# A change to a kernel

A Trainium2 kernel in Tile. Each change is traced through the code before it is run; then its result is given, and at the end why.

## The inputs

From the reference program:

~~~python
kernel_name = 'mk_gnn_preln_d2_gnn_r8_076e07'
~~~

The reference program's inputs, by name, type and shape:

~~~text
x: float32 [6250, 256]
src: int32 [100000]
dst: int32 [100000]
edge_type_6: int32 [100000]
node_type_3: int32 [6250]
L0_gnn_Wk: float32 [3, 256, 256]
L0_gnn_bk: float32 [3, 256]
L0_gnn_Wq: float32 [3, 256, 256]
L0_gnn_bq: float32 [3, 256]
L0_gnn_Wv: float32 [3, 256, 256]
L0_gnn_bv: float32 [3, 256]
L0_gnn_Wa: float32 [3, 256, 256]
L0_gnn_ba: float32 [3, 256]
L0_gnn_rel_pri: float32 [6, 4]
L0_gnn_rel_att: float32 [6, 4, 64, 64]
L0_gnn_rel_msg: float32 [6, 4, 64, 64]
L0_gnn_skip: float32 [3]
L0_gnn_ln_g: float32 [3, 256]
L0_gnn_ln_b: float32 [3, 256]
L1_gnn_W: float32 [256, 256]
L1_gnn_att_src: float32 [4, 64]
L1_gnn_att_dst: float32 [4, 64]
L1_gnn_bias: float32 [256]
L1_gnn_gamma: float32 [256]
L1_gnn_beta: float32 [256]
~~~

## The kernel

This version passes the check below. Parts that the changes do not touch are left out, as marked.

~~~python
from contextlib import ExitStack
import concourse.bass as bass
import concourse.tile as tile
from concourse import mybir
from concourse._compat import with_exitstack
from concourse.masks import make_identity
F32 = mybir.dt.float32
I32 = mybir.dt.int32
BF16 = mybir.dt.bfloat16
AF = mybir.ActivationFunctionType
OP = mybir.AluOpType
AX = mybir.AxisListType
PSUM = bass.MemoryType.PSUM
DRAM = bass.MemoryType.DRAM
P = 128
# ... lines 16 to 48 left out
):
    nc = tc.nc
    N, D = x.shape
    E = src.shape[0]
    T = Wk.shape[0]
    R, H = rel_pri.shape
    DK = D // H
# ... lines 56 to 59 left out
    NJ = 7
    WHOLE = E // (P * P)
    REST = E - WHOLE * P * P
    G = 32
    NT = NJ * P
# ... lines 65 to 68 left out
    assert D == 256 and H == 4 and DK == 64 and R < 7 and N < 8191 - BN
    assert WHOLE + 1 == NJ and NB <= 50 and REST <= 14 * P and NT % G == 0 and TC <= P and SL * SC == EL
    assert E + NB * (2 * P - 1) <= EL
    DENSE = -(-(E + NB * P) // (P * G))
    pers = ctx.enter_context(tc.tile_pool(name="pers", bufs=1))
    dram = ctx.enter_context(tc.tile_pool(name="dram", bufs=1, space=DRAM))
# ... lines 75 to 79 left out
    wprev0_d = dram.tile([1, NT], F32, name="wprev0_d")
    wnext0_d = dram.tile([1, NT], F32, name="wnext0_d")
# ... lines 82 to 86 left out
    XW = DK + 1
    xw_d = dram.tile([N, H * XW], F32, name="xw_d")
    AV = D + 2
    def dap(t, offset, ap):
        a = t[:, :]
        return bass.AP(tensor=a.tensor, offset=a.offset + offset, ap=ap)
# ... lines 93 to 142 left out
    C = G
# ... lines 144 to 146 left out
    with ExitStack() as st:
        scores = st.enter_context(tc.tile_pool(name="scorep", bufs=1))
        sbig = st.enter_context(tc.tile_pool(name="sbig", bufs=1))
        swork = st.enter_context(tc.tile_pool(name="swork", bufs=2))
# ... lines 151 to 201 left out
        for i, b in enumerate((bk, bv)):
# ... lines 203 to 210 left out
        ra_s = nconst.tile([P, FC, R, DK], F32, name="ra_s")
        rm_s = nconst.tile([P, FC, R, DK], F32, name="rm_s")
        pri = nconst.tile([P, R, H], F32, name="pri")
        nc.sync.dma_start(pri.rearrange("p r h -> p (r h)"), bcast(rel_pri, R * H))
        for h in range(H):
            rows = slice((h % 2) * DK, (h % 2 + 1) * DK)
# ... lines 217 to 302 left out
        nc.vector.tensor_tensor(
            at_block[:, 0],
            ifree[:, None, 1 : SB + 1].to_broadcast([P, NX, SB]),
            pblock_f[:, :, None].to_broadcast([P, NX, SB]),
            op=OP.is_equal,
        )
        nc.vector.tensor_tensor(
            at_block[:, 1], at_block[:, 0], ifree[:, :NX, None].to_broadcast([P, NX, SB]), op=OP.mult
# ... lines 311 to 314 left out
        for j in range(0, NX, 7):
            n = min(7, NX - j)
            nc.vector.tensor_tensor(
                at_row[:, j : j + n],
                ifree[:, None, :].to_broadcast([P, n, P]),
                prow_f[:, j : j + n, None].to_broadcast([P, n, P]),
# ... lines 321 to 343 left out
        nc.gpsimd.tensor_scalar(pri, pri, 1.0 / float(DK) ** 0.5, None, op0=OP.mult)
        for h in range(H):
            rows = slice((h % 2) * DK, (h % 2 + 1) * DK)
            nc.gpsimd.tensor_tensor(
                ra_s[rows, h // 2], ra_s[rows, h // 2], pri[rows, :, h : h + 1].to_broadcast([DK, R, DK]), op=OP.mult
# ... lines 349 to 363 left out
        def kind_of(b, engine):
            if (engine, b) not in kinds:
                n = min(8, SB - b)
                _, ks = nc.values_load_multi_w_load_instructions(
# ... lines 368 to 373 left out
                kinds.update({(engine, b + i): k for i, k in enumerate(ks)})
# ... lines 375 to 458 left out
        def relate(b, part):
# ... lines 460 to 463 left out
            ps = ps_r.tile([P, 2, 512], F32, name="rps")[:, :, : R * DK].rearrange("p a (r e) -> p a r e", r=R)
            for a in range(2):
                rows = slice(a * DK, (a + 1) * DK)
# ... lines 467 to 497 left out
        for n in (3, 3, 0, 0, 0, 0, 1, 1, 4, 4, 4):
            for _ in range(5):
                next(nodes)
# ... lines 501 to 504 left out
        def sort_edges():
# ... lines 506 to 562 left out
            def in_cols(o, a, d):
                if d <= P // 2:
                    pairs, alone, n = [], None, NT
                elif d <= P:
                    pairs, alone, n = [], (NT - P, NT), NT - P
                elif d == 2 * P:
                    pairs, alone, n = [(4 * P, NT - 2 * P)], (NT - 2 * P, 6 * P), 4 * P
                else:
                    pairs, alone, n = [(0, NT - 4 * P)], (NT - 4 * P, 4 * P), 0
# ... lines 572 to 576 left out
                if alone:
                    nc.vector.tensor_copy(o[:, alone[0] : alone[1]], a[:, alone[0] : alone[1]])
# ... lines 579 to 583 left out
            first = swork.tile([P, P], I32, name="sign_r", bufs=1)
            nc.vector.tensor_scalar(first, place, 2, None, op0=OP.bitwise_xor)
            nc.vector.tensor_scalar(first, first, 1, 31, op0=OP.logical_shift_right, op1=OP.logical_shift_left)
            nc.vector.tensor_tensor(word, word, first[:, None, :].to_broadcast([P, NJ, P]), op=OP.bitwise_xor)
            now = 0
            yield 8
            for k in range(1, 8):
# ... lines 591 to 593 left out
                if k < 7:
                    word = B[now].bitcast(I32)
                    m = sign(gray, k, [P, P], "sign_r")
                    nc.vector.tensor_tensor(word, word, m[:, None, :].to_broadcast([P, NJ, P]), op=OP.bitwise_xor)
# ... lines 598 to 656 left out
            def store(d, o, t):
                nc.sync.dma_start(dap(d, o, [[P, P], [P * P, NJ], [1, P]]), t)
# ... lines 659 to 662 left out
            for i, g in enumerate((1, 1 - P, -1, P - 1)):
# ... lines 664 to 679 left out
            for k, v in enumerate((key_f, dlh)):
# ... lines 681 to 683 left out
            after = sbig.tile([P, 2, NJ], F32, name="after")
# ... lines 685 to 692 left out
            for k, (d, wp_d, wn_d) in enumerate(((prev0_d, wprev0_d, wnext0_d), (prev_d, wprev_d, wnext_d))):
# ... lines 694 to 702 left out
                whole = sbig.tile([P, 3, NJ], F32, name="whole%d" % k)
                nc.vector.tensor_reduce(whole[:, 0, :], flag[:, :, 1:], AX.X, OP.min)
                nc.vector.tensor_tensor(whole[:, 1, :], whole[:, 0, :], flag[:, :, 0], op=OP.min)
                nc.vector.tensor_tensor(whole[:, 2, :], whole[:, 0, :], after[:, k, :], op=OP.min)
                for i, wd in ((1, wp_d), (2, wn_d)):
                    nc.sync.dma_start(dap(wd, 0, [[1, P], [P, NJ]]), whole[:, i, :])
# ... lines 709 to 718 left out
            for i, p in enumerate((0, P - 1, P - 1)):
                nc.tensor.matmul(
                    ends_ps[:, i, :], ident[:, p : p + 1].to_broadcast([P, P]), ends_in[:, i, :], start=True, stop=True
# ... lines 722 to 742 left out
            nc.vector.tensor_tensor(
                of_chunk, of_chunk, ends[:, 1, :, None].to_broadcast([P, NC, C]), op=OP.not_equal
# ... lines 745 to 748 left out
        for cost in sort_edges():
            due += cost * RATE
            while done < due:
                part = next(nodes, None)
# ... lines 753 to 770 left out
        for i, a in enumerate((ln_g, ln_b, ba)):
            nc.sync.dma_start(norm_s[:, i, :], a)
        for _ in nodes:
            pass
# ... lines 775 to 780 left out
        alpha = share
        nc.vector.memset(alpha, 0.0)
        nc.vector.tensor_scalar(kind_at, nt_c, 0.0, None, op0=OP.max)
        nc.vector.tensor_scalar(norm_s[:, 2, :], norm_s[:, 2, :], skT, None, op0=OP.mult)
        nc.sync.dma_start(norm_d, norm_s.rearrange("t i d -> t (i d)"))
        for t in range(T):
            one = swork.tile([P, NB], F32, name="one")
            nc.vector.tensor_scalar(one, nt_c, float(t), None, op0=OP.is_equal)
            nc.vector.scalar_tensor_tensor(alpha, one, sk[:, t : t + 1], alpha, op0=OP.mult, op1=OP.add)
        nc.vector.tensor_scalar(nalpha, alpha, -1.0, 1.0, op0=OP.mult, op1=OP.add)
        nc.vector.memset(QA[:, :, D:], 0.0)
    def load_queries():
        QG = 7
        for b in range(0, NB - 1, QG):
            for o, e in pieces(BN):
                (nc.sync, nc.scalar)[b // QG % 2].dma_start(
                    QA[o + 1 : e + 1, b + 1 : b + QG + 1, :D],
                    by_block(hq_d, slice(b * BN, (b + QG) * BN))[o:e, :, D:],
                )
        nc.sync.dma_start(QA[1 : LAST + 1, NB, :D], hq_d[(NB - 1) * BN : N, D:])
    def node_by_edge(pool, c, dtype=F32):
        a = pool.tile([P, G, P], BF16, name="nbe")
        nc.sync.dma_start(a.rearrange("p g e -> p (g e)"), dap(row_d, c * G * P, [[0, P], [1, G * P]]))
        o = a if dtype == BF16 else pool.tile([P, G, P], dtype, name="nbe_oh")
        nc.vector.tensor_scalar(o, a, ipart, None, op0=OP.is_equal)
        return o
    def has_edges(c):
        _, (v,) = nc.values_load_multi_w_load_instructions(
            filled[0:1, c : c + 1],
            min_val=0,
            max_val=1,
            skip_runtime_bounds_check_because="filled is 0 or 1",
        )
        return v
    def gather(to, table, index):
        nc.gpsimd.indirect_dma_start(
            out=to, out_offset=None, in_=table[:, :], in_offset=bass.IndirectOffsetOnAxis(ap=index, axis=0)
        )
    with ExitStack() as st:
        GT = 4
        NL, L = 12, 6
        cst = st.enter_context(tc.tile_pool(name="a0k", bufs=1))
        cp = st.enter_context(tc.tile_pool(name="a0c", bufs=1))
        op = st.enter_context(tc.tile_pool(name="a0o", bufs=2))
        wp = st.enter_context(tc.tile_pool(name="a0w", bufs=2))
        pq = st.enter_context(tc.tile_pool(name="a0q", bufs=2, space=PSUM))
        pt = st.enter_context(tc.tile_pool(name="a0t", bufs=3, space=PSUM))
        pp = st.enter_context(tc.tile_pool(name="a0p", bufs=3, space=PSUM))
        ring = cst.tile([P, NL, L + 1, D], F32, name="ring")
        def slot(t):
            return L - 1 - (t // NL) % L
        gathered, scored, used, limit = [0], [0], [0], [DENSE * C]
        def gather_more():
            while gathered[0] < limit[0]:
                t = gathered[0]
                if t - NL >= scored[0] or t - NL * (L - 1) >= used[0]:
                    return
                gather(
                    ring[:, t % NL, slot(t) : slot(t) + 2, :].rearrange("p a d -> p (a d)"), kv_d, idx[:, t, 0:1]
                )
                gathered[0] += 1
        def ordered(ins, mine, others):
            tc.declare_no_dep(ins.ins, group=others, reason="the TensorE reads q before it makes the sums")
            tc.add_to_no_dep_group(mine, ins.ins)
        top_row = cst.tile([P, 1], F32, name="top_row")
        keep = cst.tile([P, 1], F32, name="keep")
        nc.vector.tensor_scalar(top_row, ipart, 0.0, None, op0=OP.is_equal)
        nc.vector.tensor_scalar(keep, top_row, -1.0, 1.0, op0=OP.mult, op1=OP.add)
        run_m = cst.tile([1, 2, H, C], F32, name="run_m")
        run_s = cst.tile([1, 2, H, C], F32, name="run_s")
        whole = cst.tile([1, 2, H, C], F32, name="whole")
        nc.vector.memset(run_m, -BIG)
        nc.vector.memset(whole, -BIG)
        nc.vector.memset(run_s, 0.0)
        wend_m = cst.tile([1, NC], F32, name="wend_m")
        nc.sync.dma_start(wend_m, dap(wprev0_d, C - 1, [[0, 1], [C, NC]]))
        wend_s = cst.tile([1, NC], F32, name="wend_s")
        nc.scalar.activation(wend_s, wend_m, AF.Exp)
        def flat(v, back):
            v = v.rearrange("p h t -> p (h t)")
# ... lines 861 to 878 stand in the diff
                oh = []
                for i in range(0, 8, GT):
                    near = op.tile([P, GT, P], BF16, name="near")
                    nc.sync.dma_start(
                        near.rearrange("p g e -> p (g e)"), dap(row_d, (t0 + i) * P, [[0, P], [1, GT * P]])
                    )
                    oh.append(op.tile([P, GT, P], F32, name="nbe"))
                    nc.vector.tensor_scalar(oh[-1], near, ipart, None, op0=OP.is_equal)
                if t0 == 0:
                    load_queries()
                _, bs = nc.values_load_multi_w_load_instructions(
                    blk[0:1, t0 // 2 : t0 // 2 + 4],
                    engines=[mybir.EngineType.PE],
                    min_val=0,
                    max_val=NB - 1,
                    skip_runtime_bounds_check_because="blk is at most NB - 1",
                )
                for j in range(0, 8, 2):
                    t = t0 + j
                    qe = pq.tile([P, 2, D], F32, name="qe")
                    for i in range(2):
                        ordered(
                            nc.tensor.matmul(
                                qe[:, i, :],
                                oh[j // GT][:, j % GT + i, :],
                                QA[:, 1:, :D][:, bass.ds(bs[j // 2], 1), :].rearrange("p a d -> p (a d)"),
                                start=True,
                                stop=True,
                            ),
                            "q",
                            "sums",
                        )
                    pr = wp.tile([P, 2, H, DK], F32, name="pr")
                    lane = t % NL
                    nc.vector.tensor_tensor(
                        pr.rearrange("p t h e -> p t (h e)"), ring[:, lane : lane + 2, slot(t), :], qe, op=OP.mult
                    )
                    nc.vector.tensor_reduce(
                        att[:, :, k + j : k + j + 2].rearrange("p h t -> p t h"), pr, AX.X, OP.add
                    )
# ... lines 919 to 924 stand in the diff
            a = cp.tile([P, P], F32, name="a")
            nc.scalar.copy(a, x)
            yield
            def scans(a, flags, whole, run, op0, op1, init, late):
                rev = lambda v, back: v[:, ::-1] if back else v
                one = [cp.tile([P, P], F32, name="one%d" % i) for i in range(2)]
                for i in range(2):
                    nc.vector.tensor_tensor_scan(rev(one[i], i), rev(flags[:, i, :], i), rev(a, i), init, op0, op1)
                yield
                ps = pt.tile([1, 2, H, C], F32, name="turn")
                for i in range(2):
                    nc.tensor.transpose(
                        ps[:, i].rearrange("p h t -> p (h t)"), one[i][:, 0:1] if i else one[i][:, P - 1 : P], ident
                    )
                late()
                yield
                for i in range(2):
                    nc.scalar.copy(run[:, i, :, 1 - i : C - i], ps[:, i, :, i : C - 1 + i])
                last = cp.tile([1, H], F32, name="last")
                nc.scalar.copy(last, ps[:, 0, :, C - 1])
                yield
                into = cp.tile([1, 2, H, C], F32, name="into")
                for i in range(2):
                    nc.vector.tensor_tensor_scan(
                        flat(into[:, i], i), flat(whole[:, i], i), flat(run[:, i], i), init, op0, op1
                    )
                yield
                cps = pt.tile([P, 2], F32, name="turn")
                for i in range(2):
                    nc.tensor.transpose(
                        cps[:, i : i + 1], into[:, i].rearrange("p h t -> p (h t)"), ident[0:1, 0:1]
                    )
                end = cp.tile([1, H], F32, name="end" + op0.name, bufs=2)
                wend = (wend_m if op0 == OP.add else wend_s)[:, c : c + 1]
                nc.vector.scalar_tensor_tensor(end, into[:, 0, :, C - 1], wend, last, op0=op0, op1=op1)
                yield
                col = cp.tile([P, 2], F32, name="col")
                nc.scalar.copy(col, cps)
                yield
                both = [cp.tile([P, P], F32, name="both%d" % i) for i in range(2)]
                for i in range(2):
                    nc.vector.tensor_tensor_scan(
                        rev(both[i], i), rev(flags[:, i, :], i), rev(a, i), col[:, i : i + 1], op0, op1
                    )
                return both, end
            def hand_on_maximum():
                if c:
                    nc.vector.tensor_copy(run_m[:, 0, :, 0], before["max"])
            before = dict(res)
            both, top = yield from scans(a, keeps, whole, run_m, OP.add, OP.max, -BIG, hand_on_maximum)
            m = cp.tile([P, P], F32, name="m")
            nc.vector.tensor_max(m, both[0], both[1])
            nc.vector.tensor_scalar(m, m, -FINITE, FINITE, op0=OP.max, op1=OP.min)
            ex = cp.tile([P, P], F32, name="ex")
# ... lines 979 to 984 stand in the diff
                nc.tensor.transpose(mps.rearrange("p h t -> p (h t)"), m[:, 0:1], ident)
                yield
                carry = cp.tile([1, H], F32, name="carry")
                nc.vector.tensor_tensor(carry, before["max"], mps[:, :, 0], op=OP.subtract)
                nc.scalar.activation(carry, carry, AF.Exp, scale=cont[0:1, c : c + 1])
            def hand_on_sum():
                if c:
                    nc.vector.tensor_tensor(carry, carry, before["sum"], op=OP.mult)
                    nc.vector.tensor_copy(run_s[:, 0, :, 0], carry)
            yield
            both, total = yield from scans(ex, keeps_s, whole_s, run_s, OP.mult, OP.add, 0.0, hand_on_sum)
            den = cp.tile([P, P], F32, name="den")
            nc.vector.tensor_sub(den, both[1], ex)
            nc.vector.tensor_add(den, den, both[0])
            w = cp.tile([P, P], F32, name="w")
            nc.vector.reciprocal(w, den)
            if c:
                dps = pt.tile([1, H, C], F32, name="turn")
                nc.tensor.transpose(dps.rearrange("p h t -> p (h t)"), w[:, 0:1], ident)
            yield
            nc.vector.tensor_mul(w, w, ex)
            yield
            x = pt.tile([P, P], F32, name="turn")
            nc.tensor.transpose(x, w, ident)
            if c:
                nc.vector.tensor_tensor(carry, carry, dps[:, :, 0], op=OP.mult)
                nc.vector.tensor_scalar(carry, carry, 1.0, cont[0:1, c : c + 1], op0=OP.subtract, op1=OP.mult)
            yield
            wt = cp.tile([P, H, C], F32, name="wt", bufs=2)
            nc.scalar.copy(wt, x.rearrange("p (h t) -> p h t", h=H))
            res["max"], res["sum"], res["w"] = top, total, wt
            if c:
                fps = pt.tile([P, H], F32, name="turn")
                nc.tensor.matmul(fps, ones[0:1, :], carry, start=True, stop=True)
                factor = cp.tile([P, H], F32, name="factor", bufs=2)
                nc.scalar.activation(factor, fps, AF.Identity, bias=ones[:, 0:1])
                res["factor"] = factor
        state = {"hot": None, "regs": {}}
        def one_hots(t):
            o = wp.tile([P, GT, P], F32, name="ebn")
            nc.vector.tensor_tensor(
                o,
                ifree[:, None, :].to_broadcast([P, GT, P]),
                dl0[:, t : t + GT, None].to_broadcast([P, GT, P]),
# ... lines 1029 to 1035 stand in the diff
                t = c * C + j
                if j % GT == 0:
                    wvs[j // GT] = wp.tile([P, GT, AV], F32, name="wrows")
# ... lines 1039 to 1049 stand in the diff
                ordered(
                    nc.vector.scalar_tensor_tensor(a, a, same[:, t : t + 1], sums.pop(j), op0=OP.mult, op1=OP.add),
                    "sums",
                    "q",
                )
                del state["regs"][t]
            weigh(0)
            weigh(1)
            hot[0] = one_hots(c * C)
            if c:
                t = c * C // 2 - 1
                _, (at,) = nc.values_load_multi_w_load_instructions(
                    blk[0:1, t : t + 1],
                    engines=[mybir.EngineType.PE, mybir.EngineType.DVE],
                    min_val=0,
                    max_val=NB - 1,
                    skip_runtime_bounds_check_because="blk is at most NB - 1",
                )
                move = wp.tile([P, P], F32, name="move", bufs=1)
                nc.vector.tensor_scalar(
                    move, ifree, target[:, c : c + 1], top_row, op0=OP.is_equal, op1=OP.mult
                )
                a = QA[:, bass.ds(at, 1), :].rearrange("p a d -> p (a d)")
                ps = pp.tile([P, AV], F32, name="aps")
                nc.tensor.matmul(ps, move, a, start=True, stop=True)
                yield
                moved = wp.tile([P, AV], F32, name="moved", bufs=1)
                nc.vector.tensor_tensor(
                    moved[:, :D].rearrange("p (h e) -> p h e", h=H),
                    ps[:, :D].rearrange("p (h e) -> p h e", h=H),
                    factor[:, :, None].to_broadcast([P, H, DK]),
                    op=OP.mult,
                )
                nc.scalar.copy(moved[:, D:], ps[:, D:])
                ordered(
                    nc.vector.scalar_tensor_tensor(a, a, keep, moved, op0=OP.mult, op1=OP.add), "sums", "q"
                )
                yield
            for j in range(C):
                t = c * C + j
                if j % 8 == 0:
                    _, bs = nc.values_load_multi_w_load_instructions(
                        blk[0:1, t // 2 : t // 2 + 4],
                        engines=[mybir.EngineType.DVE],
                        min_val=0,
                        max_val=NB - 1,
                        skip_runtime_bounds_check_because="blk is at most NB - 1",
                    )
                    for i in range(4):
                        state["regs"][t + 2 * i] = bs[i]
                if j + 2 < C:
                    weigh(j + 2)
                if j % GT == 2 and j + 2 < C:
                    hot[j // GT + 1] = one_hots(t + 2)
                if j % 2 == 0:
                    sums[j] = pp.tile([P, AV], F32, name="aps")
                nc.tensor.matmul(
                    sums[j - j % 2],
                    hot[j // GT][:, j % GT, :],
                    wvs[j // GT][:, j % GT, :],
                    start=(j % 2 == 0),
                    stop=(j % 2 == 1),
                )
                if j % 8 in (2, 4, 6):
                    add(j - 2)
                if j % 8 == 7:
                    add(j - 1)
# ... lines 1117 to 1142 stand in the diff
    nc.vector.tensor_scalar(has, acc0[:, :, D + 1], 0.0, None, op0=OP.is_gt)
    nc.vector.tensor_scalar(nhas, acc0[:, :, D + 1], 0.0, None, op0=OP.is_equal)
    nc.vector.tensor_scalar(rnrel, acc0[:, :, D], 1.0, None, op0=OP.max)
    nc.vector.reciprocal(rnrel, rnrel)
    nc.vector.tensor_mul(rnrel, rnrel, has)
    nc.vector.tensor_mul(share, share, rnrel)
    with ExitStack() as st:
        cst = st.enter_context(tc.tile_pool(name="e0c", bufs=1))
        wk = st.enter_context(tc.tile_pool(name="e0w", bufs=3))
        pp = st.enter_context(tc.tile_pool(name="e0p", bufs=2, space=PSUM))
        wa_s = load_w(cst, Wa, "wa_s")
        gw_s = cst.tile([P, FC, D], F32, name="gw_s")
        nc.scalar.dma_start(gw_s, gW.rearrange("(c p) o -> p c o", p=P))
        asd = cst.tile([P, 2, D], F32, name="asd")
        nc.scalar.dma_start(asd[:, 0, :], bcast(att_src, D))
        nc.scalar.dma_start(asd[:, 1, :], bcast(att_dst, D))
        gwx = cst.tile([P, FC, H * XW + H], F32, name="gwx")
        by_head = gwx[:, :, : H * XW].rearrange("p c (h e) -> p c h e", h=H)
        for c in range(FC):
            nc.scalar.copy(by_head[:, c, :, :DK], gw_s[:, c, :].rearrange("p (h e) -> p h e", h=H))
            pr = wk.tile([P, 2, H, DK], F32, name="pr")
            nc.vector.tensor_tensor(
                pr.rearrange("p i h e -> p i (h e)"), gw_s[:, c, None, :].to_broadcast([P, 2, D]), asd, op=OP.mult
            )
            nc.vector.tensor_reduce(by_head[:, c, :, DK], pr[:, 0], AX.X, OP.add)
            nc.vector.tensor_reduce(gwx[:, c, H * XW :], pr[:, 1], AX.X, OP.add)
        a_sd = cst.tile([P, NB, 2, H], F32, name="a_sd")
        AHEAD = 3
        XB = AHEAD + 3
        xbuf = cst.tile([P, XB, D], F32, name="xbuf")
        hbuf = cst.tile([P, XB, D], F32, name="hbuf")
        tbuf = cst.tile([P, XB, P], I32, name="tbuf")
        nbuf = cst.tile([P, XB, 3, D], F32, name="nbuf")
        nc.gpsimd.memset(xbuf, 0.0)
        nc.gpsimd.memset(hbuf, 0.0)
        nc.gpsimd.memset(tbuf, -1)
        live = {}
        def fetch_rows(b):
            i = b % XB
            n = rows_of(b)
            nc.sync.dma_start(
                tbuf[:, i, 1 : n + 1],
                bass.AP(tensor=node_type.tensor, offset=node_type.offset + b * BN, ap=[[0, P], [1, n]]),
            )
            load_rows(hbuf[:, i, :], hq_d[:, :D], b)
            load_rows(xbuf[:, i, :], x, b)
            gather(nbuf[:, i].rearrange("p i d -> p (i d)"), norm_d, kind_at[:, b : b + 1])
        def turn_sums(b):
            ps = live["sums", b] = pp.tile([P, FC, P], F32, name="sums_ps")
            for c in range(FC):
                nc.tensor.transpose(ps[:, c, :], acc0[:, b, c * P : (c + 1) * P], ident)
        def masks(b):
            ps = live.pop(("sums", b))
            m = live["tm", b] = wk.tile([P, T, FC, P], F32, name="tm")
            nt = tbuf[:, b % XB, :]
            for t in range(T):
                nc.vector.scalar_tensor_tensor(
                    m[:, t], nt[:, None, :].to_broadcast([P, FC, P]), float(t), ps, op0=OP.is_equal, op1=OP.mult
                )
        def products(b):
            m = live.pop(("tm", b))
            tr = live["tr", b] = pp.tile([P, D], F32, name="tr_ps")
            for t in range(T):
                for c in range(FC):
                    nc.tensor.matmul(
                        tr, m[:, t, c, :], wa_s[:, t, c, :],
                        start=(t == 0 and c == 0), stop=(t == T - 1 and c == FC - 1),
                    )
        def skips(b):
            i = b % XB
            o = live["o", b] = wk.tile([P, D], F32, name="o")
            nc.vector.scalar_tensor_tensor(
                o, hbuf[:, i, :], nalpha[:, b : b + 1], nbuf[:, i, 2, :], op0=OP.mult, op1=OP.add
            )
        def added(b):
            i = b % XB
            xh = live["xh", b] = wk.tile([P, D], F32, name="xh")
            nc.scalar.activation(xh, hbuf[:, i, :], AF.Copy, scale=nhas[:, b : b + 1])
            nc.gpsimd.tensor_tensor(xh, xh, xbuf[:, i, :], op=OP.add)
        def spread(a, tag):
# ... lines 1223 to 1266 left out
        def rows_of_next(b):
# ... lines 1268 to 1274 left out
            nc.scalar.copy(a_sd[:, b, 0, :], xw[:, :, DK])
# ... lines 1276 to 1304 left out
    AW = DK + 2
# ... lines 1306 to 1308 left out
    with ExitStack() as st:
        GT = 4
        GC = C // GT
        DEEP = 2 * GC + 3
        cst = st.enter_context(tc.tile_pool(name="b1k", bufs=1))
        cp = st.enter_context(tc.tile_pool(name="b1c", bufs=1))
# ... lines 1315 to 1325 left out
        for i, (p, sign) in enumerate(((0, -1.0), (P - 1, 1.0))):
# ... lines 1327 to 1342 left out
        whole = cst.tile([1, 2, H, C], F32, name="whole")
        nc.vector.memset(run, -BIG)
        nc.vector.memset(whole, -BIG)
        wend = cst.tile([1, NC], F32, name="wend")
        nc.sync.dma_start(wend, dap(wprev_d, C - 1, [[0, 1], [C, NC]]))
        groups, fetched, ads, asrs, res = {}, {}, {}, {}, {}
        limit = [DENSE * GC]
        def gather_group(i):
            if i >= limit[0]:
# ... lines 1352 to 1355 left out
        def fetch(c):
            if c >= limit[0] // GC:
                return
            keeps = cp.tile([P, 2, P], F32, name="keeps", bufs=2)
            for i in range(2):
                for h in range(H):
                    nc.sync.dma_start(
                        keeps[h * C : (h + 1) * C, i, :], dap(prev_d, c * C * P + i, [[P, C], [1, P]])
                    )
            halves = []
            for k in range(0, C, C // 2):
                near = op.tile([P, C // 2, P], BF16, name="near")
                nc.sync.dma_start(
                    near.rearrange("p g e -> p (g e)"), dap(row_d, (c * C + k) * P, [[0, P], [1, C // 2 * P]])
                )
                halves.append(near)
            fetched[c] = keeps, halves
        def fetch_ends(c):
            for i, wd in enumerate((wprev_d, wnext_d)):
                nc.sync.dma_start(whole[:, i, :, 1 - i : C - i], dap(wd, c * C + i, [[0, 1], [0, H], [1, C - 1]]))
        def source_scores(c, g):
            if c >= limit[0] // GC:
                return
            if g == 0:
                asrs[c] = cp.tile([P, H, C], F32, name="asr", bufs=2)
            nc.scalar.copy(
                asrs[c][:, :, g * GT : (g + 1) * GT], groups[c * GC + g][:, :, :, DK].rearrange("p t h -> p h t")
            )
        def destination_scores(c):
            ps = pa.tile([P, 2, 512], F32, name="ad")
            half = ps[:, :, : C // 2 * 6 * H].rearrange("p a (t w) -> p a t w", w=6 * H)
            for k, near in enumerate(fetched[c][1]):
                nc.vector.tensor_scalar(near, near, ipart, None, op0=OP.is_equal)
                yield
                for j in range(C // 2):
                    t = c * C + k * C // 2 + j
                    if j % 8 == 0:
                        _, bs = nc.values_load_multi_w_load_instructions(
# ... lines 1394 to 1408 left out
            ad3 = cp.tile([P, C, 3, 2 * H], F32, name="ad3")
            nc.scalar.copy(ad3.rearrange("p (a t) s w -> p a t (s w)", a=2), half)
            yield
            ad = cp.tile([P, C, 2 * H], F32, name="ad", bufs=2)
# ... lines 1413 to 1415 left out
        def chain(c):
            keeps, asr, ad = fetched.pop(c)[0], asrs.pop(c), ads.pop(c)
# ... lines 1418 to 1420 left out
            e = cp.tile([P, H, C], F32, name="e")
            nc.vector.tensor_add(e, asr, ad[:, :H, :])
            nc.vector.scalar_tensor_tensor(e, e, 0.2, e, op0=OP.mult, op1=OP.max)
            top = cp.tile([P, H, C], F32, name="top")
# ... lines 1425 to 1429 left out
            a = cp.tile([P, P], F32, name="a")
            nc.scalar.copy(a, x)
            yield
            one = [cp.tile([P, P], F32, name="one%d" % i) for i in range(2)]
            for i in range(2):
                nc.vector.tensor_tensor_scan(rev(one[i], i), rev(keeps[:, i, :], i), rev(a, i), -BIG, OP.add, OP.max)
            if c:
                nc.vector.tensor_copy(run[:, 0, :, 0], res["end"])
# ... lines 1438 to 1444 left out
            last = cp.tile([1, H], F32, name="last")
            nc.scalar.copy(last, ps[:, 0, :, C - 1])
            yield
            into = cp.tile([1, 2, H, C], F32, name="into")
            for i in range(2):
                nc.vector.tensor_tensor_scan(
                    rev(flat(into[:, i]), i), rev(flat(whole[:, i]), i), rev(flat(run[:, i]), i), -BIG, OP.add, OP.max
                )
            if c + 1 < limit[0] // GC:
# ... lines 1454 to 1458 left out
            res["end"] = cp.tile([1, H], F32, name="end", bufs=2)
            nc.vector.scalar_tensor_tensor(
                res["end"], into[:, 0, :, C - 1], wend[:, c : c + 1], last, op0=OP.add, op1=OP.max
            )
            yield
            col = cp.tile([P, 2], F32, name="col")
            nc.scalar.copy(col, cps)
            yield
            for i in range(2):
                nc.vector.tensor_tensor_scan(
                    rev(one[i], i), rev(keeps[:, i, :], i), rev(a, i), col[:, i : i + 1], OP.add, OP.max
# ... lines 1470 to 1475 left out
            m = cp.tile([P, H, C], F32, name="m", bufs=2)
            nc.scalar.copy(m, x.rearrange("p (h t) -> p h t", h=H))
            yield
            ex = cp.tile([P, 2, H, C], F32, name="ex", bufs=2)
# ... lines 1480 to 1482 left out
            if c:
                ps = pt.tile([P, H], F32, name="turn")
                nc.tensor.matmul(ps, sel[:, 1, :], res["m"][:, :, C - 1], start=True, stop=False)
                nc.tensor.matmul(ps, sel[:, 0, :], m[:, :, 0], start=False, stop=True)
                yield
                scale = cp.tile([P, H], F32, name="scale", bufs=2)
                nc.vector.tensor_scalar(scale, ps, goes_on[:, c : c + 1], None, op0=OP.mult)
            nc.scalar.activation(ex, ex, AF.Exp)
            ex_p = side[:, 1 + c % 2, :].rearrange("p (h t) -> p h t", h=H)
            nc.scalar.copy(ex_p, ex[:, 0])
            res["m"] = m
            yield
            if c:
                nc.scalar.activation(scale, scale, AF.Exp)
            ends = cp.tile([P, C, H, 2], F32, name="ends", bufs=2)
            by_tile = ex.rearrange("p i h t -> p i t h")
            nc.vector.tensor_tensor(
                ends[:, :, :, 1], by_tile[:, 1], start[:, tiles, 1:2].to_broadcast([P, C, H]), op=OP.mult
            )
            nc.vector.tensor_add(ends[:, :, :, 0], ends[:, :, :, 1], by_tile[:, 0])
            res[c] = ex, ends, scale, ex_p
        ready, sums, regs = {}, {}, {}
        def prepare(i, part):
            if i >= limit[0]:
                return
            c, g = i // GC, i % GC
            ex, ends, _, ex_p = res[c]
            rows = groups[i]
            mine = slice(g * GT, (g + 1) * GT)
            HA = H // 2
            if part == 0:
                ready[i] = wp.tile([P, GT, H, AW], F32, name="wrows"), wp.tile([P, GT, P], F32, name="ebn")
                nc.scalar.copy(ready[i][0][:, :, :, DK:], ends[:, mine])
            wv, oh = ready[i]
            for h in range(HA):
                nc.scalar.activation(
                    wv[:, part, h, :DK],
                    rows[:, part, h, :DK],
# ... lines 1521 to 1523 left out
            if part == 1:
                nc.vector.tensor_tensor(
                    wv[:, :, HA:, :DK],
                    rows[:, :, HA:, :DK],
                    ex_p[:, HA:, mine].rearrange("p h t -> p t h")[:, :, :, None].to_broadcast([P, GT, H - HA, DK]),
                    op=OP.mult,
                )
            if part == 2:
                nc.vector.tensor_tensor(
                    oh,
                    ifree_p[:, None, :].to_broadcast([P, GT, P]),
                    dl[:, i * GT : (i + 1) * GT, None].to_broadcast([P, GT, P]),
# ... lines 1536 to 1540 left out
        def multiply(t):
            if t % 8 == 0:
                _, bs = nc.values_load_multi_w_load_instructions(
# ... lines 1544 to 1551 left out
            wv, oh = ready[t // GT]
            if t % 2 == 0:
                sums[t] = pp.tile([P, H * AW], F32, name="aps")
            nc.tensor.matmul(
                sums[t - t % 2],
                oh[:, t % GT, :],
                wv[:, t % GT].rearrange("p h e -> p (h e)"),
# ... lines 1559 to 1561 left out
        def add(t):
# ... lines 1563 to 1565 left out
            if t % C == 0 and t:
                scale = res[t // C][2]
                nc.vector.tensor_tensor(a, a, scale[:, :, None].to_broadcast([P, H, AW]), op=OP.mult)
            nc.vector.tensor_tensor(a, a, sums.pop(t).rearrange("p (h e) -> p h e", h=H), op=OP.add)
        with tc.manual_schedule():
# ... lines 1571 to 1574 left out
            for _ in destination_scores(0):
                pass
# ... lines 1577 to 1580 left out
            for _ in chain(0):
                next(soon, None)
            for _ in soon:
                pass
# ... lines 1585 to 1589 left out
            for c in range(DENSE):
                ahead = chain(c + 1) if c + 1 < DENSE else iter(())
                soon = destination_scores(c + 2) if c + 2 < DENSE else iter(())
                for j in range(C):
                    t = c * C + j
                    i = t // GT
                    if c and j in (3, 7):
                        source_scores(c + 1, GC - 2 + j // 4)
                        if j == 7:
                            next(ahead, None)
                    elif j > 7 or c == 0:
                        next(ahead, None)
                    next(soon, None)
                    multiply(t)
                    add(t - 2)
                    if j + GT == C:
                        for _ in ahead:
                            pass
# ... lines 1608 to 1610 left out
                for _ in soon:
                    pass
                fetch(c + 3)
            add(DENSE * C - 2)
        for c in range(DENSE, NC):
            with tc.If(has_edges(c) > 0):
                limit[0] += GC
# ... lines 1618 to 1622 left out
                for _ in destination_scores(c):
                    pass
                for _ in chain(c):
                    pass
# ... lines 1627 to 1633 left out
    with ExitStack() as st:
        cst = st.enter_context(tc.tile_pool(name="e1c", bufs=1))
# ... lines 1636 to 1645 left out
        for o, i in ((es, DK + 1), (den, DK)):
            nc.vector.tensor_tensor(
                o, acc1[:, :, :, i], nhas[:, :, None].to_broadcast([P, NB, H]), op=OP.add
# ... lines 1649 to 1651 left out
        for i, a in enumerate((g_bias, gamma, beta)):
# ... lines 1653 to 1655 left out
        for g, (b, n) in enumerate(groups):
            xs = xbuf[:, g % XB]
            full = n if b + n < NB else n - 1
            if b:
                nc.sync.dma_start(
                    xs[:, :full].rearrange("p b h e -> p b (h e)"),
                    dap(xw_d, (b * BN - 1) * H * XW, [[H * XW, P], [BN * H * XW, full], [1, H * XW]]),
# ... lines 1663 to 1673 left out
            xw = wk.tile([P, GB, H, DK], F32, name="xw")
            xv = xw[:, :n]
            nc.vector.tensor_tensor(
                xv, xs[:, :n, :, :DK], es[:, b : b + n, :, None].to_broadcast([P, n, H, DK]), op=OP.mult
            )
            nc.vector.tensor_tensor(xv, xv, acc1[:, b : b + n, :, :DK], op=OP.add)
            nc.vector.tensor_tensor(xv, xv, den[:, b : b + n, :, None].to_broadcast([P, n, H, DK]), op=OP.mult)
# ... lines 1681 to 1729 left out
        for o in range(0, N, GN * P):
            w = min(GN * P, N - o)
            r = wk.tile([P, GN, D], F32, name="r")
            whole = w // P
            rest = w - whole * P
            if whole:
                nc.sync.dma_start(r[:, :whole, :], r_d[o : o + whole * P, :].rearrange("(b p) d -> p b d", p=P))
            if rest:
                nc.sync.dma_start(r[:rest, whole, :], r_d[o + whole * P : o + w, :])
            low = wk.tile([P, FC, GN * P], F32, name="low")
            high = wk.tile([P, FC, GN * P], F32, name="high")
            for t, f in ((low, AF.Exp), (high, AF.Relu)):
# ... lines 1742 to 1765 left out
            if whole:
                nc.sync.dma_start(out[o : o + whole * P, :].rearrange("(b p) d -> p b d", p=P), y[:, :whole, :])
            if rest:
                nc.sync.dma_start(out[o + whole * P : o + w, :], y[:rest, whole, :])
# ... lines 1770 to 1776 left out
def kernel(**inputs):
# ... lines 1778 to 1788 left out
    for i, (shape, dtype) in enumerate(_OUTS):
# ... lines 1790 to 1796 left out
~~~

## The check

Each version is built for the chip and then run in the instruction-level simulator with its race detector on. The run must end, and the outputs must be finite and agree with the reference within bounds. A version can fail by a data race, a semaphore race, a deadlock, NaN or inf, wrong values, a read of memory that it has not written, or a refusal by the build. The simulator fills memory that was never written with NaN and refuses most reads of bytes that still belong to an earlier tile. Tile gives a tile its slot at its first write; tiles of one tag take their slots in the order in which the code first writes them, while other ready work may be reordered; a deadlock over slots is found when the kernel is built.

## Change 1, to the kernel above

~~~diff
--- before.py
+++ after.py
@@ -861,18 +861,11 @@
             return v[:, ::-1] if back else v
         def chain(c, res):
             keeps = cp.tile([P, 2, P], F32, name="keeps", bufs=2)
-            for i, wd in enumerate((wprev0_d, wnext0_d)):
+            for i in range(2):
                 for h in range(H):
                     nc.sync.dma_start(
                         keeps[h * C : (h + 1) * C, i, :], dap(prev0_d, c * C * P + i, [[P, C], [1, P]])
                     )
-                nc.sync.dma_start(
-                    whole[:, i, :, 1 - i : C - i], dap(wd, c * C + i, [[0, 1], [0, H], [1, C - 1]])
-                )
-            keeps_s = cp.tile([P, 2, P], F32, name="keeps_s")
-            nc.scalar.activation(keeps_s, keeps, AF.Exp)
-            whole_s = cp.tile([1, 2, H, C], F32, name="whole_s")
-            nc.scalar.activation(whole_s, whole, AF.Exp)
             att = cp.tile([P, H, C], F32, name="att", bufs=2)
             for k in range(0, C, 8):
                 t0 = c * C + k
@@ -919,6 +912,10 @@
                     scored[0] = t + 2
                     gather_more()
                     yield
+            for i, wd in enumerate((wprev0_d, wnext0_d)):
+                nc.sync.dma_start(
+                    whole[:, i, :, 1 - i : C - i], dap(wd, c * C + i, [[0, 1], [0, H], [1, C - 1]])
+                )
             x = pt.tile([P, P], F32, name="turn")
             nc.tensor.transpose(x, att.rearrange("p h t -> p (h t)"), ident)
             yield
@@ -979,6 +976,10 @@
             nc.vector.tensor_sub(ex, a, m)
             yield
             nc.scalar.activation(ex, ex, AF.Exp)
+            keeps_s = cp.tile([P, 2, P], F32, name="keeps_s")
+            nc.scalar.activation(keeps_s, keeps, AF.Exp)
+            whole_s = cp.tile([1, 2, H, C], F32, name="whole_s")
+            nc.scalar.activation(whole_s, whole, AF.Exp)
             carry = None
             if c:
                 mps = pt.tile([1, H, C], F32, name="turn")
@@ -1029,7 +1030,7 @@
                 op=OP.is_equal,
             )
             return o
-        def bulk(c, w, factor):
+        def bulk(c, w, factor, alone=False):
             wvs, sums = {}, {}
             hot = {}
             def weigh(j):
@@ -1039,11 +1040,23 @@
                     nc.scalar.copy(wvs[j // GT][:, :, D:], start[:, t : t + GT, :])
                 wv = wvs[j // GT]
                 v = ring[:, t % NL, slot(t) + 1, :]
-                for h in range(H):
+                HA = H // 2 if alone else H
+                for h in range(HA):
                     cols = slice(h * DK, (h + 1) * DK)
                     nc.scalar.activation(wv[:, j % GT, cols], v[:, cols], AF.Copy, scale=w[:, h, j : j + 1])
-                used[0] = t + 1
-                gather_more()
+                if alone and j % 2:
+                    lane = t % NL - 1
+                    nc.vector.tensor_tensor(
+                        wv[:, j % GT - 1 : j % GT + 1, HA * DK : D].rearrange("p t (h e) -> p t h e", e=DK),
+                        ring[:, lane : lane + 2, slot(t) + 1, HA * DK :].rearrange("p t (h e) -> p t h e", e=DK),
+                        w[:, HA:, j - 1 : j + 1]
+                        .rearrange("p h t -> p t h")[:, :, :, None]
+                        .to_broadcast([P, 2, H - HA, DK]),
+                        op=OP.mult,
+                    )
+                if not alone or j % 2:
+                    used[0] = t + 1
+                    gather_more()
             def add(j):
                 t = c * C + j
                 a = QA[:, bass.ds(state["regs"][t], 1), :].rearrange("p a d -> p (a d)")
@@ -1117,26 +1130,35 @@
                 yield
         res = {}
         gather_more()
-        for _ in chain(0, res):
-            pass
+        HEAD = C // 2 - 2
+        first, ahead = chain(0, res), chain(1, res)
+        for _ in range(C // 2):
+            next(first)
+        for k, _ in enumerate(first):
+            if k < HEAD:
+                next(ahead)
         for c in range(DENSE):
-            todo = bulk(c, res["w"], res.get("factor"))
-            ahead = chain(c + 1, res) if c + 1 < DENSE else iter(())
+            todo = bulk(c, res["w"], res.get("factor"), c == DENSE - 1)
+            later = chain(c + 2, res) if c + 2 < DENSE else iter(())
+            early = 0
             for k in range(C // 2):
                 next(ahead, None)
                 if k in (1, 3) or k % 2 and k > 4:
                     next(todo, None)
             for _ in todo:
-                next(ahead, None)
+                if next(ahead, "none") == "none" and early < HEAD and gathered[0] - scored[0] >= NL - 2:
+                    next(later, None)
+                    early += 1; print("early",c,early,gathered,scored,used)
             for _ in ahead:
                 pass
+            ahead = later
         for c in range(DENSE, NC):
             with tc.If(has_edges(c) > 0):
                 limit[0] += C
                 gather_more()
                 for _ in chain(c, res):
                     pass
-                for _ in bulk(c, res["w"], res["factor"]):
+                for _ in bulk(c, res["w"], res["factor"], True):
                     pass
     acc0 = QA[:, :NB, :]
     adst = pers.tile([P, NB, 3, 2 * H], BF16, name="adst")
~~~

### Trace

1. The hunks, in order.
 - chain start: the `whole` loads and the `keeps_s`/`whole_s` exponentials are removed; `keeps` (bufs=2) is still loaded there.
 - After the score loop: the two `whole` DMAs reappear.
 - After `activation(ex, ex, AF.Exp)`: `keeps_s` and `whole_s` reappear.
 - `bulk`: gains `alone`; `weigh` splits the heads between ScalarE and VectorE, and `used[0]` advances only on odd j in that mode.
 - Driver: `HEAD = C // 2 - 2`; chain(1) is started during chain(0); chain(c+2) is started during bulk(c) under a guard; a `print` is added.
 - Tail: `bulk(..., True)`.

2. Moved `whole` loads. Who writes `whole` before its first read? The DMAs run after the score loop, and `scans(a, keeps, whole, ...)` reads it afterwards in the same generator. The columns not loaded keep the earlier `memset(whole, -BIG)`. Chain c+1 is at most in its score loop while chain c scans, since HEAD is 14 of 16 pairs, so the single `whole` is not refilled early in program order. This closes.

3. `keeps_s`, `whole_s`. Both are written before `yield from scans(ex, keeps_s, whole_s, ...)`. `whole` has not been changed since its load. Closes.

4. `weigh` with `alone`. C = G = 32, H = 4, HA = 2. On odd j, `lane = t % NL - 1`; t is odd and NL = 12, so lane is even and lane+1 is at most 11. `slot(t)` equals `slot(t-1)` because the pair lies in one group of twelve. The destination `[:, j%4-1 : j%4+1, 128:256]` views as [P,2,2,64], the source likewise, and the weight slice as [P,2,2] broadcast. All are SBUF operands on VectorE with equal shapes. Before the matmul for j, weigh(j+1) has been issued: before j = 0 both weigh(0) and weigh(1) run, and at j the call is weigh(j+2). An even j needs its half written by weigh(j+1), issued one trip earlier. Closes.

5. Ring geometry. `slot(t) = 5 - (t // 12) % 6`; gather t writes slots slot(t) and slot(t)+1 of lane t % 12. `gather_more` stops when `t - 12 >= scored` or `t - 60 >= used`. Group t//12 = 0 writes slots 5,6; group 4 (t = 48..59) writes 1,2; group 5 (t = 60..71) writes 0,1. So slot 0 of any lane is first written by t = 60 or later. No `memset(ring)` stands among the printed lines, and this section is printed without gaps that touch it.

6. Yields of the first chain. There is no yield before the score loop; each of its 16 trips (j in 0,2,4,6 for k in 0,8,16,24) ends with `scored[0] = t + 2`, `gather_more()`, `yield`. `for _ in range(C // 2): next(first)` takes those 16: scored = 32, used = 0, gathered = 44.

7. Remaining yields of chain(0): transpose 1, copy 1, first `scans` 6, after `tensor_sub` 1, before the second scans 1, second `scans` 6, after reciprocal 1, after mul 1, after transpose 1, giving 19. The `if c:` yield with `mps` is skipped for c = 0. So k runs 0 to 18 and `next(ahead)` runs for k = 0..13: 14 trips of chain(1).

8. Those 14 trips. The first does t = 32,33 and the last (p = 13) t = 58,59. Are those gathered? For t = 59 the limit is 59 - 60 = -1 >= 0, false, and 59 - 12 = 47 is below scored by the time scored reaches 48. For t = 60, 60 - 60 = 0 >= used = 0 is true, so gathering stops at gathered = 60. Pair 58,59 is present. HEAD fits exactly, with nothing left over.

9. Entry to `for c in range(DENSE)`, c = 0. `todo = bulk(0, ...)` creates a generator and runs nothing of it, so used stays 0. At k = 0 the body first calls `next(ahead, None)`, without a guard; `next(todo, None)` runs only for k in (1, 3) or odd k above 4. Does this `next(ahead)` find its tiles gathered? It resumes chain(1) after its fourteenth yield: scored = 60, `gather_more` had returned with gathered = 60, and the next trip is k = 24, j = 4, with t = 32 + 28 = 60.

10. That trip issues `nc.vector.tensor_tensor(pr, ring[:, lane : lane + 2, slot(t), :], qe, ...)` with lane = 0 and slot(60) = 5 - 5 = 0. It reads `ring[:, 0:2, 0, :]`. By step 5 the first writers are gathers 60 and 61, which need used of at least 1 and 2, and used is raised only by `weigh(0)` and `weigh(1)` inside the first `next(todo)` at k = 1. The gathers therefore come after the read in program order. Tile orders accesses as traced, so it keeps the gather behind this read rather than the reverse.

11. Could an unseen earlier write cover those bytes? `ring` is a tile of pool `a0k`, bufs=1, allocated in this scope; other slots of lanes 0 and 1 come from t = 0,12,24,36,48 and t = 1,13,25,37,49, covering slots 6 down to 1. Slot 0 is uncovered. The bytes are either never written or left from an earlier pool's tile.

12. k = 1 continues the fault: pair 62,63 (lane 2, slot 0) is scored before `next(todo)` as well, with gathered still at 60. In the old driver, chain(1) began at bulk(0)'s start and reached pair 14 only at k = 14, after several `next(todo)` calls; the head start removes that lead.

13. Later passes. The guard `gathered[0] - scored[0] >= NL - 2` protects the early trips, but the unconditional 16 trips of the next c have no such guard; with early = 14 the same state recurs at used = 32(c+1). The `print` has no effect on the build.

14. Forecast. The shape, operand and buffer checks on the moved blocks close. The score of tiles 60 and 61 reads ring bytes that no earlier instruction has written, on every schedule, since program order itself places the gather later. NaN scores would be the consequence, but the read of unwritten or stale memory comes first.

Verdict before the run: it reads memory that it has not written, or goes out of bounds (chance of passing: 4 in 100).

### Result

The version read memory that it had not written, or went out of bounds.

~~~text
RuntimeError: Attempt to read data for sbuf tensor ring_4518 (id: 458) accessed memory that's potentially conflicting with
  - sort_s_195 (line 230, id: 43)
~~~

## Why change 1 failed

Another version passed the same check. Against the failing version:

~~~diff
--- before.py
+++ after.py
@@ -1142,13 +1142,15 @@
             later = chain(c + 2, res) if c + 2 < DENSE else iter(())
             early = 0
             for k in range(C // 2):
+                while scored[0] < (c + 2) * C and gathered[0] < min(scored[0] + 4, limit[0]):
+                    next(todo)
                 next(ahead, None)
                 if k in (1, 3) or k % 2 and k > 4:
                     next(todo, None)
             for _ in todo:
-                if next(ahead, "none") == "none" and early < HEAD and gathered[0] - scored[0] >= NL - 2:
+                if next(ahead, "none") == "none" and early < HEAD and gathered[0] - scored[0] == NL:
                     next(later, None)
-                    early += 1; print("early",c,early,gathered,scored,used)
+                    early += 1
             for _ in ahead:
                 pass
             ahead = later
~~~

The message names `ring` and bytes still belonging to `sort_s`. It does not name the reader, which is likely the `pr` product in chain(1).

The head start runs 16 trips of chain(0) and then 14 (`HEAD = C // 2 - 2`) of chain(1), so `scored` is 60. At t = 60, `t - NL * (L - 1) >= used[0]` is 0 >= 0, so gathering stops with `gathered` at 60. At c = 0, k = 0 the loop calls `next(ahead, None)` before any `next(todo, None)`. Trip t = 60 then reads `ring[:, lane : lane + 2, slot(t), :]` with lane 0 and slot 0. Only groups with t // 12 = 5, that is t = 60 and later, first write slot 0, and gathers 60 and 61 need `used` of 1 and 2, which only `weigh` raises.

The repair's `while` calls `next(todo)` first. The first call runs weigh(0) to weigh(2), the second weigh(3), so `gathered` reaches 64 before the read. The stricter `== NL` test limits the early trips. This cures the order; it does not just silence the check.

The deciding rule comes from the code and the message: the write must precede the read in program order. A chip would be harmed too, since these scores would come from stale bytes (not run).

The trace in hindsight. Steps 6 to 10 decided it: 16 trips, 14 trips, `gathered` 60, then an unguarded read of tiles 60 and 61. The cause is the right one. Step 13 is false where it says "with early = 14 the same state recurs": in bulk(0) `used` is at most 32, so `gathered` is at most 92, and the guard then lets chain(2) go from 64 to at most 84, which is 10 trips, not 14. The unguarded loop could still overrun later: from 84, with `used` 34 after the first `next(todo)`, k = 5 would read tile 94 with `gathered` at 94 (not run). The repaired version's `while` covers that place as well. Step 11's doubt is settled: the bytes belonged to an earlier tile, `sort_s`.

To carry over. When a software pipeline is given a head start, recount the producer's limit against the consumer's position at the first unguarded step, with the other limiting counter still at its starting value.
